# A change to a kernel

A Trainium2 kernel in raw Bass. Each change is traced through the code before it is run; then its result is given, and at the end why.

## The inputs

From the reference program:

~~~python
kernel_name = 'mk_gnn_preln_d1_gnn_r8_719f78'
~~~

The reference program's inputs, by name, type and shape:

~~~text
x: float32 [12500, 128]
src: int32 [212500]
dst: int32 [212500]
edge_attr_128: float32 [212500, 128]
edge_weight1: float32 [212500, 1]
L0_gnn_Wq: float32 [128, 128]
L0_gnn_bq: float32 [128]
L0_gnn_Wk: float32 [128, 128]
L0_gnn_bk: float32 [128]
L0_gnn_Wv: float32 [128, 128]
L0_gnn_bv: float32 [128]
L0_gnn_Wo: float32 [128, 128]
L0_gnn_bo: float32 [128]
L0_gnn_lam: float32 []
~~~

## The kernel

This version passes the check below. Parts that the changes do not touch are left out, as marked.

~~~python
import itertools
from contextlib import ExitStack
import concourse.bass as bass
from concourse import mybir
ALU = mybir.AluOpType
ACT = mybir.ActivationFunctionType
AX_X = mybir.AxisListType.X
F32 = mybir.dt.float32
I32 = mybir.dt.int32
BF16 = mybir.dt.bfloat16
P = 128
N, E, F = 12500, 212500, 128
H, D = 8, 16
SCALE = 1.0 / D ** 0.5
EPS = 1e-5
SLOPE = 0.1
NT = -(-N // P)
NPAD = P * NT
HALF = NT // 14
NSTEP = NT // HALF
NCH = -(-E // (P * P))
T = NCH * P
EPAD = P * T
SUP = 16
NSUP = P // SUP
GRP = 4
NG = SUP // GRP
QUAD = 4
RING = 2 * NG
RST = 4
A = 3
CH = A * H
W1 = P + 1
ROW = 3 * CH
BIG = 2.0 ** 100
NN = NT + 1
NCOL = NCH * NSUP
NQUAD = NCOL // QUAD
NGRP = NCOL * NG
LB = 11
NB = NN // LB
NEARLY = 7
NBUF = 5
BUF = tuple(m % NBUF for m in range(NB))
PLACED = NEARLY * LB - 1
TINY = 2.0 ** -63
WIDE = (HALF,) * (NSTEP - 1) + (5, HALF - 5)
FROM = tuple(sum(WIDE[:k]) for k in range(len(WIDE)))
assert NCOL >= NN and NB * LB == NN and NB % 2 and NCOL % QUAD == 0 and SUP * H == P
def need(eng, sem, n):
    if not isinstance(n, int) or n > 0:
        eng.wait_ge(sem, n)
def gnn_kernel(nc, x, idx, dst_rows, dst_prev, dst_first, tile_first, ea, dist, wqvT, bqv, wkT, bk, woT, bo, lam,
               ident_in, iota_in, ramp_in, node_in, heads_in, out):
    q_tab = nc.dram_tensor("q_tab", (NPAD + P, F), F32, kind="Internal").ap()
    near_tab = nc.dram_tensor("near_tab", (NSUP, NCH, SUP, P), BF16, kind="Internal").ap()
    v_tab = nc.dram_tensor("v_tab", (NPAD, F), F32, kind="Internal").ap()
    pa_tab = nc.dram_tensor("pa_tab", (P, NCH, (A + 1) * W1), F32, kind="Internal").ap()
    state = nc.dram_tensor("state", (EPAD, ROW), F32, kind="Internal").ap()
# ... lines 60 to 64 left out
    with ExitStack() as ctx:
        def sb(name, shape, dt=F32):
            return ctx.enter_context(nc.sbuf_tensor(name, shape, dt))
        def sem(name):
            return ctx.enter_context(nc.semaphore(name))
# ... lines 70 to 100 left out
        def count(dve, m):
            dve.wait_ge(rows_in[BUF[m]], 16 * LB * (BUF[:m].count(BUF[m]) + 1))
            need(dve, rows_used, m)
            nc.vector.tensor_tensor(le[:, :, :], rows_i[:, BUF[m], :].rearrange("p (l i) -> p l i", i=P),
                                    nid[:, m * LB:(m + 1) * LB].unsqueeze(2).to_broadcast([P, LB, P]), ALU.is_le
                                    ).then_inc(le_ready, 1)
            dve.wait_ge(le_ready, m + 1)
            nc.vector.tensor_reduce(cnt[:, m * LB:(m + 1) * LB], le[:, :, :], AX_X, ALU.add).then_inc(rows_used, 1)
        def fetch_rows(pool, m, tile_i):
            if BUF[m] in BUF[:m]:
                pool.wait_ge(rows_used, max(k for k in range(m) if BUF[k] == BUF[m]) + 1)
            pool.sem_inc(rows_turns, 1)
            for j in range(LB):
                pool.indirect_dma_start(out=rows_i[:, BUF[m], j * P:(j + 1) * P], out_offset=None, in_=dst_rows,
                                        in_offset=bass.IndirectOffsetOnAxis(
                                            ap=tile_i[:, m * LB + j:m * LB + j + 1], axis=0)
                                        ).then_inc(rows_in[BUF[m]], 16)
        def fetch_sources(pool, q, g):
            for j in range(GRP):
                r = (NG * q + g) % RING
                pool.indirect_dma_start(out=qsrc[:, r, j, :], out_offset=None, in_=q_tab,
                                        in_offset=bass.IndirectOffsetOnAxis(
                                            ap=idx_sb[:, q, g * GRP + j:g * GRP + j + 1], axis=0)
                                        ).then_inc(q_in[r], 16)
        def fetch_results(pool, k):
            for j in range(WIDE[k]):
                at = FROM[k] + j + 1
                pool.indirect_dma_start(out=st[:, k % RST, j, :], out_offset=None, in_=state,
                                        in_offset=bass.IndirectOffsetOnAxis(ap=last_i[:, at:at + 1], axis=0)
                                        ).then_inc(st_in[k % RST], 16)
        block = ctx.enter_context(nc.Block())
# ... lines 132 to 134 left out
def node_pass(nc, env):
# ... lines 136 to 143 left out
    NLOAD = 9
    PARTS = (range(0, HALF // 2 + 1), range(HALF // 2 + 1, HALF))
    with ExitStack() as ctx:
        def sb(name, shape, dt=F32):
            return ctx.enter_context(nc.sbuf_tensor(name, shape, dt))
        def psum(name, shape):
            return ctx.enter_context(nc.psum_tensor(name, shape, F32))
# ... lines 151 to 183 left out
        at_f = sb("at_f", [P, 3])
        pa = sb("pa", [P, NCH, 2, W1])
        pen = pa[:, :, 0, 1:W1]
        att = pa[:, :, 1, 1:W1]
        bits = rows_i[:, 0:2, :].rearrange("p b n -> p (b n)").bitcast(BF16)
        at_row = bits[:, 0:T].rearrange("p (c n) -> p c n", n=P)
# ... lines 190 to 192 left out
        def by_chunk(tile):
            return tile.rearrange("p (c i) -> p c i", i=P)
# ... lines 195 to 233 left out
        def _(sp):
            def load(k, b):
                need(sp, stat_step, k - 1)
                sp.dma_start(xs[:, bass.ds(k * HALF, HALF), :].rearrange("p t f -> p (t f)"),
                             x_v[:, bass.ds(k * HALF * F, HALF * F)]).then_inc(x_in[b], 16)
            def store(k, b):
                sp.wait_ge(qv_copied, 2 * k + 2)
                sp.dma_start(q_v[:, bass.ds(k * HALF * F, HALF * F)], qs[:, b, :, :]).then_inc(q_out[b], 16)
                sp.dma_start(v_v[:, bass.ds(k * HALF * F, HALF * F)], vs[:, b, :, :]).then_inc(v_out[b], 16)
            sp.dma_start(first_i[:, :], dst_first.rearrange("o (p c) -> (o p) c", c=NCH)).then_inc(first_in, 16)
            sp.dma_start(ramp[:, :], env["ramp_in"].to_broadcast([P, P])).then_inc(first_in, 16)
# ... lines 245 to 264 left out
            sp.wait_ge(near_ready, 1)
            for a in range(NSUP):
                sp.dma_start(near_tab.rearrange("a c m i -> a m c i")[a], near[a * SUP:(a + 1) * SUP, :, :]
                             ).then_inc(near_out, 16)
        @block.scalar
        def _(act):
# ... lines 271 to 279 left out
            def spread(k, b):
                act.wait_ge(mv_ready, k + 1)
                nc.scalar.activation(sd[:, bass.ds(k * HALF, HALF)], mv[:, b, :, 1], ACT.Sqrt,
                                     bias=eps_sb[:, 0:1]).then_inc(sd_ready, 1)
            def norm_relu(k, b):
                act.wait_ge(nmr_ready, k + 1)
                for j in range(HALF):
                    n = bass.ds(k * HALF + j, 1)
                    h = nc.scalar.activation(hb[:, b, j, :], xs[:, n, :].rearrange("p o f -> p (o f)"), ACT.Relu,
                                             bias=nmr[:, n], scale=rstd[:, n])
                h.then_inc(h_ready, 1)
            def copy_turned(k, b):
                act.wait_ge(hT_ready, k + 1)
                need(act, qv_ready, 2 * k - 2)
                nc.scalar.copy(hT[:, b, :, :], hT_ps[:, b, 0:HALF, :]).then_inc(hT_copied, 1)
            act.wait_ge(made, 1)
            spread(0, 0)
# ... lines 297 to 303 left out
            def pair(w):
                copy_turned(2 * w - 1, 1)
                spread(2 * w + 2, 0)
                norm_relu(2 * w + 1, 1)
                copy_turned(2 * w, 0)
                spread(2 * w + 3, 1)
                norm_relu(2 * w + 2, 0)
# ... lines 311 to 318 left out
            for a in range(A - 1):
                act.dma_start(pa_tab[:, :, a * W1:(a + 1) * W1], pa[:, :, 0, :]).then_inc(pa_out, 16)
            act.wait_ge(clipped_ready, 1)
            nc.scalar.activation(clipped[:, :], clipped[:, :], ACT.Ln).then_inc(ln_ready, 1)
            act.wait_ge(ln_ready, 1)
            nc.scalar.activation(power[:, :], clipped[:, :], ACT.Exp, scale=lam_sb[:, 0:1]).then_inc(power_ready, 1)
            act.wait_ge(pa_ready, 1)
            act.dma_start(pa_tab[:, :, (A - 1) * W1:], pa[:, :, :, :].rearrange("p c k i -> p c (k i)")
                          ).then_inc(pa_out, 16)
        @block.tensor
        def _(pe):
            def turn(k, b):
                pe.wait_ge(h_ready, k + 1)
                need(pe, hT_copied, k - 1)
                for j in range(HALF):
                    t = nc.tensor.transpose(hT_ps[:, b, j, :], hb[:, b, j, :], ident[:, :])
                t.then_inc(hT_ready, 1)
            def project(k, b):
                pe.wait_ge(hT_copied, k + 1)
                for part, tiles in enumerate(PARTS):
                    need(pe, qv_copied, 2 * k - 1 + part)
                    for j in tiles:
                        m = nc.tensor.matmul(qv_ps[:, j, :], hT[:, b, j, :], wqv_sb[:, :], start=True, stop=True)
                    m.then_inc(qv_ready, 1)
# ... lines 343 to 360 left out
        def _(pool):
            nc.gpsimd.memset(pa[:, :, 0, 0:1], -BIG).then_inc(pa_heads, 1)
            nc.gpsimd.memset(pa[:, :, 1, 0:1], 0.0).then_inc(pa_heads, 1)
            pool.wait_ge(tiles_ready, 2)
            for m in range(NEARLY):
                fetch_rows(pool, m, tile_i)
        @block.vector
        def _(dve):
# ... lines 369 to 373 left out
                def against(n, tile):
                    return ramp[:, 0:n].unsqueeze(1).to_broadcast([P, NCH, n]), tile.unsqueeze(2).to_broadcast([P, NCH, n])
# ... lines 376 to 390 left out
            def take_tiles():
                dve.wait_ge(tiles_counted, 1)
                nc.vector.tensor_scalar(tile_f[:, :], tiles_ps, -1.0, 0.0, ALU.add, ALU.max).then_inc(tiles_ready, 1)
                dve.wait_ge(tiles_ready, 1)
                nc.vector.tensor_copy(tile_i[:, :], tile_f[:, :]).then_inc(tiles_ready, 1)
            def normalise(k, b):
                dve.wait_ge(sd_ready, k + 1)
                n = bass.ds(k * HALF, HALF)
                nc.vector.reciprocal(rstd[:, n], sd[:, n]).then_inc(rstd_ready, 1)
                dve.wait_ge(rstd_ready, k + 1)
                nc.vector.scalar_tensor_tensor(out=nmr[:, n], in0=mv[:, b, :, 0], scalar=-1.0, in1=rstd[:, n],
                                               op0=ALU.mult, op1=ALU.mult).then_inc(nmr_ready, 1)
            def node_stats(k, w, b):
                dve.wait_ge(x_in[b], 16 * (w + 1))
                for j in range(HALF):
                    s = nc.vector.bn_stats(stats[:, b, j, :],
                                           xs[:, bass.ds(k * HALF + j, 1), :].rearrange("p o f -> p (o f)"))
                s.then_inc(stat_step, 1)
                dve.wait_ge(stat_step, k + 1)
                need(dve, nmr_ready, k - 1)
                dve.sem_inc(dve_turns, 1)
                for j in range(HALF):
                    a = nc.vector.bn_aggr(mv[:, b, j, :], stats[:, b, j, :])
                a.then_inc(mv_ready, 1)
            def take_qv(k, w, b):
                need(dve, q_out[b], 16 * w)
                need(dve, v_out[b], 16 * w)
                for part, tiles in enumerate(PARTS):
                    dve.wait_ge(qv_ready, 2 * k + 1 + part)
                    j0, j1 = tiles[0], tiles[-1] + 1
                    for o, c0 in ((qs, 0), (vs, F)):
                        c = nc.vector.tensor_tensor(o[:, b, j0:j1, :], qv_ps[:, j0:j1, c0:c0 + F],
                                                    bqv_sb[:, None, c0:c0 + F].to_broadcast([P, j1 - j0, F]),
                                                    ALU.add)
                    c.then_inc(qv_copied, 1)
            def pair(w, ahead):
                for b in range(2):
                    k = 2 * w + b
                    if ahead > b:
                        node_stats(k + 3, w + 1 + b, 1 - b)
                    if ahead >= b:
                        normalise(k + 2, b)
                    take_qv(k, w, b)
            def marks():
# ... lines 435 to 438 left out
                dve.wait_ge(step, 3)
                nc.vector.tensor_scalar(pen, by_chunk(same[:, :]), -1.0, BIG, ALU.add, ALU.mult).then_inc(pen_ready, 1)
                nc.vector.tensor_tensor(near[:, :, :], by_chunk(dst_i[:, 0, :]),
                                        dst_i[:, 0, ::P].unsqueeze(2).to_broadcast([P, NCH, P]), ALU.subtract
                                        ).then_inc(near_ready, 1)
                dve.wait_ge(dist_in, 16)
                dve.wait_ge(pen_ready, 1)
                nc.vector.tensor_scalar(keep[:, :], dist_sb[:, :], TINY, lam0[:, 0:1], ALU.is_ge, ALU.max
                                        ).then_inc(step, 1)
                dve.wait_ge(step, 4)
                nc.vector.tensor_scalar(clipped[:, :], dist_sb[:, :], TINY, None, ALU.max).then_inc(clipped_ready, 1)
                nc.vector.tensor_tensor(mine, dst_i[:, 0, :], nfirst[:, 1:2].to_broadcast([P, T]), ALU.is_equal
                                        ).then_inc(step, 1)
# ... lines 452 to 458 left out
                dve.wait_ge(step, 9)
                nc.vector.scalar_tensor_tensor(out=whole_pen[:, :], in0=nfirst[:, 2:3], scalar=BIG, in1=cont_pen[:, :],
                                               op0=ALU.mult, op1=ALU.add).then_inc(step, 1)
                nc.vector.tensor_copy(at_i[:, 0:1], nfirst[:, 3:4]).then_inc(step, 1)
                dve.wait_ge(step, 11)
                nc.vector.tensor_scalar(at_i[:, 1:2], at_i[:, 0:1], P - 1, None, ALU.bitwise_and).then_inc(step, 1)
                dve.wait_ge(step, 12)
                nc.vector.tensor_copy(at_f[:, 0:1], at_i[:, 1:2]).then_inc(step, 1)
                dve.wait_ge(step, 13)
                nc.vector.tensor_tensor(at_f[:, 1:2], nfirst[:, 3:4], at_f[:, 0:1], ALU.subtract).then_inc(step, 1)
                nc.vector.scalar_tensor_tensor(out=at_f[:, 2:3], in0=at_f[:, 0:1], scalar=float(SUP),
                                               in1=nid[:, NCOL:NCOL + 1], op0=ALU.mult, op1=ALU.add).then_inc(step, 1)
                dve.wait_ge(step, 15)
                nc.vector.scalar_tensor_tensor(out=at_f[:, 0:1], in0=at_f[:, 1:2], scalar=float(P), in1=at_f[:, 2:3],
                                               op0=ALU.mult, op1=ALU.add).then_inc(step, 1)
                dve.wait_ge(step, 16)
                nc.vector.tensor_copy(fix_i[:, :], at_f[:, 0:1]).then_inc(step, 1)
            mark_tiles()
            node_stats(0, 0, 0)
            take_tiles()
            node_stats(1, 0, 1)
            normalise(0, 0)
            node_stats(2, 1, 0)
            normalise(1, 1)
            dve.wait_ge(consts, 16 * NLOAD)
            nc.vector.tensor_scalar(lam0[:, :], lam_sb[:, :], 0.0, None, ALU.is_le).then_inc(step, 1)
            pair(0, 2)
            for w in range(1, NSTEP // 2):
                pair(w, min(2, 2 * (NSTEP // 2 - 1 - w) - 1))
                if w == 3 or w == 4:
                    count(dve, w - 3)
            marks()
            dve.wait_ge(step, 17)
            dve.wait_ge(power_ready, 1)
            nc.vector.tensor_tensor(att, by_chunk(power[:, :]), by_chunk(keep[:, :]), ALU.mult).then_inc(pa_ready, 1)
        def nodes_done(eng):
            eng.wait_ge(h_ready, NSTEP)
            eng.wait_ge(hT_copied, NSTEP)
            eng.wait_ge(qv_copied, 2 * NSTEP)
            eng.wait_ge(pa_ready, 1)
            for b in range(2):
                eng.wait_ge(q_out[b], 16 * (NSTEP // 2))
                eng.wait_ge(v_out[b], 16 * (NSTEP // 2))
            eng.wait_ge(zeros_out, 16)
            eng.wait_ge(near_out, 16 * NSUP)
            eng.wait_ge(pa_out, 16 * A)
        return nodes_done
def edge_pass(nc, env):
    ident, wk_sb, bk_col, heads, node_col, nid, tile_f, cnt = (env[k] for k in (
        "ident", "wk_sb", "bk_col", "heads", "node_col", "nid", "tile_f", "cnt"))
    bases, last_i, has, fix_i, whole_pen, cont_pen = (env[k] for k in (
        "bases", "last_i", "has", "fix_i", "whole_pen", "cont_pen"))
    idx_sb, idx_in, count, qsrc, q_in, tile_i, fetch_rows, fetch_sources, fetch_results = (env[k] for k in (
        "idx_sb", "idx_in", "count", "qsrc", "q_in", "tile_i", "fetch_rows", "fetch_sources", "fetch_results"))
    q_tab, idx, ea, state, state_u, near_tab, pa_tab, dst_rows = (env[k] for k in (
        "q_tab", "idx", "ea", "state", "state_u", "near_tab", "pa_tab", "dst_rows"))
    with ExitStack() as ctx:
        def sb(name, shape, dt=F32):
            return ctx.enter_context(nc.sbuf_tensor(name, shape, dt))
        def psum(name, shape):
            return ctx.enter_context(nc.psum_tensor(name, shape, F32))
        sem = env["sem"]
        ea_sb = sb("ea_sb", [P, QUAD, SUP * P])
        near_sb = sb("near_sb", [P, QUAD, SUP, P], BF16)
        picked = sb("picked", [P, 2])
        pa_sb = sb("pa_sb", [P, QUAD, A + 1, W1])
        window = sb("window", [P, RING, GRP, F])
        onehot = sb("onehot", [P, 2, GRP * P])
        kq = sb("kq", [P, 2, 2, GRP * P])
        prod = sb("prod", [P, 2, A, GRP * P])
        terms = sb("terms", [P, 2, A, W1])
        sums = sb("sums", [P, 2, 3, A, W1])
        diffs = sb("diffs", [P, 2, A, W1])
        shifted = sb("shifted", [P, A, P])
        held = sb("held", [P, NSUP, 3, A])
        rows = sb("rows", [P, 2, SUP, ROW])
        last_f = sb("last_f", [P, NN])
        edge_i = sb("edge_i", [P, 4, NT], I32)
        edge_f = sb("edge_f", [P, 8, NT])
        ends_rows = sb("ends_rows", [P, 3, CH])
        flat = window[0:CH, :, :, :].rearrange("p g j f -> p (g j f)")
        def part_of(at, k, n):
            return flat[:, at:at + k * n].rearrange("p (k n) -> p k n", k=k)
        ends = part_of(0, 5, P)
        open_ = part_of(5 * P, 3, W1)
        diff, fac, scaled = (part_of(5 * P + 3 * W1 + 2 * P * k, 2, P) for k in range(3))
        carry_t = onehot[0:CH, 0, 0:3 * P].rearrange("p (k n) -> p k n", k=3)
        pens = sb("pens", [P, 2, CH])
        carry = sb("carry", [P, 3, CH])
        fix = sb("fix", [P, 3, CH])
        best = sb("best", [P, CH])
        cdiff = sb("cdiff", [P, 2, CH])
        cfac = sb("cfac", [P, 2, CH])
        part = sb("part", [P, 2, 2, CH])
        fixed = sb("fixed", [P, 3, CH])
        k_ps = psum("k_ps", [P, 2, GRP * P])
        qd_ps = psum("qd_ps", [P, GRP * P])
        qs_ps = psum("qs_ps", [P, 2, GRP * P])
        max_ps = psum("max_ps", [P, A, W1])
        lg_ps = psum("lg_ps", [P, A, W1])
        t_ps = psum("t_ps", [P, 4 * P])
        near_in = [sem(f"near_in{q}") for q in range(QUAD)]
        ea_in = [sem(f"ea_in{q}") for q in range(QUAD)]
        pa_in = [sem(f"pa_in{q}") for q in range(QUAD)]
        window_in = [sem(f"window_in{r}") for r in range(RING)]
        onehot_ready = sem("onehot_ready")
        k_ready = sem("k_ready")
        k_copied = sem("k_copied")
        qd_ready = sem("qd_ready")
        qd_copied = sem("qd_copied")
        qs_turned = sem("qs_turned")
        kd_ready = sem("kd_ready")
        prods_ready = sem("prods_ready")
        heads_summed = sem("heads_summed")
        logits_used = sem("logits_used")
        held_ready = sem("held_ready")
        terms_ready = sem("terms_ready")
        max_ready = sem("max_ready")
        max_copied = sem("max_copied")
        shift_ready = sem("shift_ready")
        diffs_ready = sem("diffs_ready")
        exps_ready = sem("exps_ready")
        weighted_ready = sem("weighted_ready")
        sums_ready = sem("sums_ready")
        sums_turned = sem("sums_turned")
        rows_ready = sem("rows_ready")
        rows_out = [sem("rows_out0"), sem("rows_out1")]
        ones_ready = sem("ones_ready")
        pool_turns = sem("pool_turns1")
        step = sem("tile_step")
        edge_step = sem("edge_step")
        ends_in = sem("ends_in")
        fix_in = sem("fix_in")
        fix_out = sem("fix_out")
        pens_ready = sem("pens_ready")
        ends_turned = sem("ends_turned")
        join_step = sem("join_step")
# ... lines 596 to 603 left out
        def over_units(eng, unit):
            for q in range(QUAD):
                unit(0, q)
            with eng.Fori(1, NQUAD - 1) as h:
                for q in range(QUAD):
                    unit(h, q)
            for q in range(QUAD):
                unit(NQUAD - 1, q)
        def exists(h, q, m):
            return not (isinstance(h, int) and not 0 <= NG * (QUAD * h + q) + m < NGRP)
        def is_last(h, q):
            return isinstance(h, int) and QUAD * h + q == NCOL - 1
        def slot(q, m):
            return (NG * q + m) % RING, (NG * q + m) // RING
        def scanned(h, q):
            return None if isinstance(h, int) and QUAD * h + q < 1 else QUAD * h + q - 1
        @block.sync
        def _(sp):
            env["nodes_done"](sp)
            sp.wait_ge(env["bases_in"], 16)
            def unit(h, q):
                u = QUAD * h + q
                if not isinstance(h, int) or h > 0:
                    sp.wait_ge(qs_turned, NG * (u - QUAD + 1))
                    sp.dma_start(idx_sb[:, q, :], idx[bass.ds(u, 1), :, :].rearrange("a p n -> (a p) n")
                                 ).then_inc(idx_in[q], 16)
                need(sp, onehot_ready, NG * (u - QUAD + 1))
                sp.dma_start(near_sb[:, q, :, :].rearrange("p m i -> p (m i)"),
                             near_tab[bass.ds(u % NSUP, 1), bass.ds(u // NSUP, 1), :, :].rearrange(
                                 "a c m i -> (a c) (m i)").to_broadcast([P, SUP * P])).then_inc(near_in[q], 16)
                need(sp, k_ready, NG * (u - QUAD + 1))
                sp.dma_start(ea_sb[:, q, :], ea[bass.ds(u, 1), :, :].rearrange("a p n -> (a p) n")
                             ).then_inc(ea_in[q], 16)
                for g in range(NG):
                    r, _ = slot(q, g)
                    _, base = nc.values_load_multi_w_load_instructions(
                        bases[0:1, bass.ds(u * SUP + g * GRP, GRP)], engines=(mybir.EngineType.SP,),
                        min_val=0, max_val=N, skip_runtime_bounds_check_because="dst is a node's number")
                    need(sp, qd_ready, NG * u + g - RING + 1)
                    for j in range(GRP):
                        sp.dma_start(window[:, r, j, :], q_tab[bass.ds(base[j], P), :]).then_inc(window_in[r], 16)
                need(sp, weighted_ready, u - QUAD + 1)
                sp.dma_start(pa_sb[:, q, :, :].rearrange("p k i -> p (k i)"),
                             pa_tab[bass.ds(u % NSUP * SUP, SUP), bass.ds(u // NSUP, 1), :].to_broadcast(
                                 [SUP, H, (A + 1) * W1])).then_inc(pa_in[q], 16)
            over_units(sp, unit)
            for b in range(2):
                sp.wait_ge(rows_out[b], 16 * (NCOL // 2))
            sp.dma_start(ends_rows[:, :, :].rearrange("p k c -> p (k c)"), state_u[NCOL - NSUP:NCOL, P - 1, :, :]
                         ).then_inc(ends_in, 16)
            sp.wait_ge(ends_in, 16)
        @block.gpsimd
        def _(pool):
            def unit(h, q):
                u = QUAD * h + q
                pool.wait_ge(idx_in[q], 16 * (h + 1))
                for g in range(NG):
                    need(pool, qs_turned, NG * u + g - RING + 1)
                    pool.sem_inc(pool_turns, 1)
                    fetch_sources(pool, q, g)
# ... lines 664 to 670 left out
            pool.indirect_dma_start(out=fix[:, :, :].rearrange("p k c -> p (k c)"), out_offset=None, in_=state,
                                    in_offset=bass.IndirectOffsetOnAxis(ap=fix_i[:, 0:1], axis=0)
                                    ).then_inc(fix_in, 16)
            fetch_rows(pool, NB - 1, tile_i)
            pool.wait_ge(fixed_ready, 1)
            pool.indirect_dma_start(out=state, out_offset=bass.IndirectOffsetOnAxis(ap=fix_i[:, 0:1], axis=0),
                                    in_=fixed[:, :, :].rearrange("p k c -> p (k c)"), in_offset=None
                                    ).then_inc(fix_out, 16)
# ... lines 679 to 685 left out
        def _(pe):
            def sums_of_heads(h, q, m):
                n = NG * (QUAD * h + q) + m
                g = m % NG
                pe.wait_ge(prods_ready, n + 1)
                if g == 0:
                    need(pe, logits_used, QUAD * h + q + m // NG)
                for j in range(GRP):
                    t = nc.tensor.matmul(lg_ps[2 * SUP * j:2 * SUP * (j + 1), :, 1:W1], heads[:, g, :],
                                         prod[:, m % 2, :, j * P:(j + 1) * P], start=g == 0, stop=g == NG - 1)
                t.then_inc(heads_summed, 1)
            def keys(h, q, m):
                n = NG * (QUAD * h + q) + m
                p, g = (q + m // NG) % QUAD, m % NG
                if g == 0:
                    pe.wait_ge(ea_in[p], 16 * (h + (q + m // NG) // QUAD + 1))
                need(pe, kd_ready, n - 1)
                nc.tensor.matmul(k_ps[:, m % 2, :], wk_sb[:, :], ea_sb[:, p, g * GRP * P:(g + 1) * GRP * P],
                                 start=True, stop=True).then_inc(k_ready, 1)
            def pick(h, q, m):
                n = NG * (QUAD * h + q) + m
                r, w = slot(q, m)
                pe.wait_ge(window_in[r], 16 * GRP * (2 * h + w + 1))
                need(pe, qd_copied, n)
                pe.wait_ge(onehot_ready, n + 1)
                for j in range(GRP):
                    at = slice(j * P, (j + 1) * P)
                    t = nc.tensor.matmul(qd_ps[:, at], window[:, r, j, :], onehot[:, m % 2, at], start=True, stop=True)
                t.then_inc(qd_ready, 1)
            def turn(h, q, m):
                n = NG * (QUAD * h + q) + m
                r, w = slot(q, m)
                need(pe, prods_ready, n - 1)
                pe.wait_ge(q_in[r], 16 * GRP * (2 * h + w + 1))
                for j in range(GRP):
                    t = nc.tensor.transpose(qs_ps[:, m % 2, j * P:(j + 1) * P], qsrc[:, r, j, :], ident[:, :])
                t.then_inc(qs_turned, 1)
            def turn_sums(v, b, k):
                if k == 0:
                    pe.wait_ge(max_copied, v + 1)
                else:
                    pe.wait_ge(sums_ready, v + 1)
                need(pe, rows_ready, 3 * v + k)
                for a in range(A):
                    t = nc.tensor.transpose(t_ps[:, a * P:(a + 1) * P], sums[:, b, k, a, 1:W1],
                                            ident[:, :])
                t.then_inc(sums_turned, 1)
            def unit(h, q):
                v = scanned(h, q)
                for g in range(NG):
                    if exists(h, q, g + 1):
                        pick(h, q, g + 1)
                        keys(h, q, g + 1)
                    if is_last(h, q) and g == NG - 1:
                        for k in range(3):
                            turn_sums(NCOL - 2, 0, k)
                    if exists(h, q, g - 1) and g != 1:
                        sums_of_heads(h, q, g - 1)
                    if g < 3 and v is not None and (not isinstance(v, int) or v > 0):
                        turn_sums(v - 1, q % 2, g)
                    if exists(h, q, g + 1):
                        turn(h, q, g + 1)
                    if g == 1:
                        sums_of_heads(h, q, g - 1)
            env["nodes_done"](pe)
            keys(0, 0, 0)
            pick(0, 0, 0)
            turn(0, 0, 0)
            over_units(pe, unit)
            sums_of_heads(NQUAD, 0, -1)
            for k in range(3):
                turn_sums(NCOL - 1, 1, k)
            pe.wait_ge(ends_in, 16)
            pe.wait_ge(pens_ready, 2)
            for k in range(3):
                nc.tensor.transpose(k_ps[0:CH, 0, k * P:(k + 1) * P], ends_rows[:, k, :], ident[:, :])
            for k in range(2):
                t = nc.tensor.transpose(qd_ps[0:CH, k * P:(k + 1) * P], pens[:, k, :], ident[:, :])
            t.then_inc(ends_turned, 1)
            pe.wait_ge(carry_ready, 3)
            for k in range(3):
                t = nc.tensor.transpose(qs_ps[:, 0, k * CH:(k + 1) * CH], carry_t[:, k, :], ident[0:CH, 0:CH])
            t.then_inc(carry_turned, 1)
        @block.scalar
        def _(act):
            def take_k(h, q, m):
                n = NG * (QUAD * h + q) + m
                act.wait_ge(k_ready, n + 1)
                need(act, prods_ready, n - 1)
                nc.scalar.activation(kq[:, m % 2, 0, :], k_ps[:, m % 2, :], ACT.Identity, bias=bk_col[:, 0:1]
                                     ).then_inc(k_copied, 1)
            def take_qd(h, q, m):
                n = NG * (QUAD * h + q) + m
                act.wait_ge(qd_ready, n + 1)
                nc.scalar.copy(kq[:, m % 2, 1, :], qd_ps[:, :]).then_inc(qd_copied, 1)
            def seed(v):
                act.wait_ge(heads_summed, NG * (v + 1))
                need(act, held_ready, v - 1)
                nc.scalar.copy(lg_ps[:, :, 0], held[:, bass.ds(v % NSUP, 1), 0, :].rearrange("p s a -> p (s a)"))
                need(act, sums_ready, v)
                nc.scalar.copy(terms[:, 0:2, :, 0], held[:, bass.ds(v % NSUP, 1), 1:3, :].rearrange(
                    "p s k a -> p (s k) a")).then_inc(terms_ready, 1)
            def take_max(v, b):
                act.wait_ge(max_ready, v + 1)
                nc.scalar.copy(sums[:, b, 0, :, :], max_ps[:, :, :]).then_inc(max_copied, 1)
            def exps(v):
                act.wait_ge(diffs_ready, v + 1)
                nc.scalar.activation(terms[:, 0, :, 1:W1], diffs[:, 1, :, 1:W1], ACT.Exp, scale=SCALE)
                nc.scalar.activation(max_ps[:, :, :], diffs[:, 0, :, :], ACT.Exp, scale=SCALE).then_inc(exps_ready, 1)
            def take_rows(v, b, k):
                act.wait_ge(sums_turned, 3 * v + k + 1)
                if k == 0:
                    need(act, rows_out[b], 16 * (v // 2))
                nc.scalar.copy(rows[:, b, :, k * CH:(k + 1) * CH].rearrange("p r (a h) -> p a r h", a=A),
                               t_ps[:, 0:A * P].rearrange("p (a r h) -> p a r h", a=A, h=H)
                               ).then_inc(rows_ready, 1)
            def hold(v, b):
                nc.scalar.copy(held[:, bass.ds(v % NSUP, 1), :, :].rearrange("p s k a -> p (s k) a"),
                               sums[:, b, :, :, P]).then_inc(held_ready, 1)
            def store(v, b):
                act.wait_ge(rows_ready, 3 * (v + 1))
                act.dma_start(state_u[bass.ds(v, 1), :, :, :].rearrange("u p r k -> (u p) (r k)"),
                              rows[:, b, :, :].rearrange("p r k -> p (r k)")).then_inc(rows_out[b], 16)
            def finish_unit(v, b):
                take_rows(v, b, 2)
                hold(v, b)
                store(v, b)
            def unit(h, q):
                v = scanned(h, q)
                for g in range(NG):
                    if exists(h, q, g + 1):
                        take_qd(h, q, g + 1)
                        take_k(h, q, g + 1)
                    done = v is not None and (not isinstance(v, int) or v > 0)
                    if g == 0 and v is not None:
                        seed(v)
                    if g < 2 and done:
                        take_rows(v - 1, q % 2, g)
                    if g == 0 and v is not None:
                        take_max(v, 1 - q % 2)
                    if g == 2 and done:
                        finish_unit(v - 1, q % 2)
                    if g == 2 and v is not None:
                        exps(v)
                    if is_last(h, q) and g == NG - 1:
                        take_rows(NCOL - 2, 0, 0)
                        take_rows(NCOL - 2, 0, 1)
                        finish_unit(NCOL - 2, 0)
            env["nodes_done"](act)
            act.wait_ge(ones_ready, 3)
            take_k(0, 0, 0)
            take_qd(0, 0, 0)
            over_units(act, unit)
            seed(NCOL - 1)
            take_max(NCOL - 1, 1)
            take_rows(NCOL - 1, 1, 0)
            exps(NCOL - 1)
            take_rows(NCOL - 1, 1, 1)
            finish_unit(NCOL - 1, 1)
            act.wait_ge(diff_ready, 1)
            nc.scalar.activation(fac, diff, ACT.Exp, scale=SCALE).then_inc(fac_ready, 1)
            act.wait_ge(cdiff_ready, 1)
            nc.scalar.activation(cfac[:, :, :], cdiff[:, :, :], ACT.Exp, scale=SCALE).then_inc(cfac_ready, 1)
            for b in range(2):
                act.wait_ge(rows_out[b], 16 * (NCOL // 2))
        @block.vector
        def _(dve):
            env["nodes_done"](dve)
            nc.vector.memset(held[:, :, 0, :], -BIG).then_inc(ones_ready, 1)
            nc.vector.memset(held[:, :, 1:3, :], 0.0).then_inc(ones_ready, 1)
            nc.vector.memset(diffs[:, 0, :, 0:1], -BIG).then_inc(ones_ready, 1)
            def pick_mask(h, q, m):
                n = NG * (QUAD * h + q) + m
                p, g = (q + m // NG) % QUAD, m % NG
                if g == 0:
                    dve.wait_ge(near_in[p], 16 * (h + (q + m // NG) // QUAD + 1))
                need(dve, qd_ready, n - 1)
                nc.vector.tensor_scalar(onehot[:, m % 2, :].rearrange("p (j i) -> p j i", j=GRP),
                                        near_sb[:, p, :, :].rearrange("p (j g) i -> p g j i", g=NG)[:, g, :, :],
                                        node_col[:, 0:1], None, ALU.is_equal, ALU.add, accum_out=picked[:, m % 2:m % 2 + 1]
                                        ).then_inc(onehot_ready, 1)
            def products(h, q, g):
                n = NG * (QUAD * h + q) + g
                dve.wait_ge(k_copied, n + 1)
                dve.wait_ge(qd_copied, n + 1)
                need(dve, heads_summed, n - 1)
                nc.vector.scalar_tensor_tensor(out=prod[:, g % 2, 2, :], in0=k_ps[:, g % 2, :], scalar=bk_col[:, 0:1],
                                               in1=kq[:, g % 2, 1, :], op0=ALU.add, op1=ALU.mult
                                               ).then_inc(kd_ready, 1)
                dve.wait_ge(qs_turned, n + 1)
                nc.vector.tensor_tensor(prod[:, g % 2, 0:2, :],
                                        qs_ps[:, g % 2, :].unsqueeze(1).to_broadcast([P, 2, GRP * P]),
                                        kq[:, g % 2, :, :], ALU.mult).then_inc(prods_ready, 1)
            def running_max(v, p, n, b):
                dve.wait_ge(terms_ready, v + 1)
                dve.wait_ge(pa_in[p], 16 * n)
                need(dve, sums_turned, 3 * (v - 1))
                need(dve, held_ready, v - 1)
                pen = pa_sb[:, p, 0:A, :]
                nc.vector.tensor_tensor_scan(max_ps[:, :, :].rearrange("p a i -> p (a i)"),
                                             pen.rearrange("p a i -> p (a i)"),
                                             lg_ps[:, :, :].rearrange("p a i -> p (a i)"), -BIG, ALU.add, ALU.max
                                             ).then_inc(max_ready, 1)
                dve.wait_ge(max_copied, v + 1)
                nc.vector.tensor_tensor(diffs[:, 1, :, 1:W1], lg_ps[:, :, 1:W1], sums[:, b, 0, :, 1:W1], ALU.subtract
                                        ).then_inc(logits_used, 1)
                nc.vector.tensor_tensor(shifted[:, :, :], max_ps[:, :, 0:P],
                                        pen[:, :, 1:W1], ALU.add).then_inc(shift_ready, 1)
                dve.wait_ge(shift_ready, v + 1)
                nc.vector.tensor_tensor(diffs[:, 0, :, 1:W1], shifted[:, :, :], max_ps[:, :, 1:W1], ALU.subtract
                                        ).then_inc(diffs_ready, 1)
            def running_sums(v, p, b):
                dve.wait_ge(exps_ready, v + 1)
                nc.vector.tensor_tensor(terms[:, 1, :, 1:W1], terms[:, 0, :, 1:W1],
                                        pa_sb[:, p, A, 1:W1].unsqueeze(1).to_broadcast([P, A, P]), ALU.mult
                                        ).then_inc(weighted_ready, 1)
                dve.wait_ge(weighted_ready, v + 1)
                for k in (1, 2):
                    s = nc.vector.tensor_tensor_scan(sums[:, b, k, :, :].rearrange("p a i -> p (a i)"),
                                                     max_ps[:, :, :].rearrange("p a i -> p (a i)"),
                                                     terms[:, k - 1, :, :].rearrange("p a i -> p (a i)"), 0.0,
                                                     ALU.mult, ALU.add)
                s.then_inc(sums_ready, 1)
            def unit(h, q):
                v = scanned(h, q)
                p, n = (q - 1) % QUAD, h + (q + QUAD - 1) // QUAD
                early = isinstance(h, int) and h == 0
                for g in range(NG):
                    if is_last(h, q) and g == 3:
                        running_sums(v, p, 1 - q % 2)
                    products(h, q, g)
                    if early and (g == 2 or q == QUAD - 1 and g == 1):
                        count(dve, 2 + q + (q == QUAD - 1 and g == 2))
                    if early and q == QUAD - 1 and g == 2:
                        dve.wait_ge(env["rows_used"], NEARLY)
                        place(0, PLACED, 0)
                    if exists(h, q, g + 2):
                        pick_mask(h, q, g + 2)
                    if g == 0 and v is not None:
                        running_max(v, p, n, 1 - q % 2)
                    if g == 3 and v is not None and not is_last(h, q):
                        running_sums(v, p, 1 - q % 2)
            def join_ends():
                dve.wait_ge(ends_turned, 1)
                nc.vector.tensor_copy(ends[:, 0:3, :], k_ps[0:CH, 0, 0:3 * P].rearrange("p (k n) -> p k n", k=3))
                nc.vector.tensor_copy(ends[:, 3:5, :], qd_ps[0:CH, 0:2 * P].rearrange("p (k n) -> p k n", k=2)
                                      ).then_inc(join_step, 1)
                dve.wait_ge(join_step, 1)
                nc.vector.tensor_tensor_scan(open_[:, 0, 1:W1], ends[:, 3, :], ends[:, 0, :], -BIG, ALU.add, ALU.max
                                             ).then_inc(join_step, 1)
                dve.wait_ge(join_step, 2)
                nc.vector.tensor_tensor(diff[:, 0, :], open_[:, 0, 0:P], ends[:, 3, :], ALU.add
                                        ).then_inc(join_step, 1)
                nc.vector.tensor_tensor(diff[:, 1, :], ends[:, 0, :], open_[:, 0, 1:W1], ALU.subtract)
                dve.wait_ge(join_step, 3)
                nc.vector.tensor_tensor(diff[:, 0, :], diff[:, 0, :], open_[:, 0, 1:W1], ALU.subtract
                                        ).then_inc(diff_ready, 1)
                dve.wait_ge(fac_ready, 1)
                for k in range(2):
                    m = nc.vector.tensor_tensor(scaled[:, k, :], ends[:, 1 + k, :], fac[:, 1, :], ALU.mult)
                m.then_inc(join_step, 1)
                dve.wait_ge(join_step, 4)
                for k in range(2):
                    m = nc.vector.tensor_tensor_scan(open_[:, 1 + k, 1:W1], fac[:, 0, :], scaled[:, k, :], 0.0,
                                                     ALU.mult, ALU.add)
                m.then_inc(join_step, 1)
                dve.wait_ge(join_step, 5)
                nc.vector.tensor_tensor(carry_t[:, 0, :], open_[:, 0, 0:P], ends[:, 4, :], ALU.add
                                        ).then_inc(carry_ready, 1)
                for k in (1, 2):
                    nc.vector.tensor_copy(carry_t[:, k, :], open_[:, k, 0:P]).then_inc(carry_ready, 1)
# ... lines 957 to 959 left out
            def join_fix():
                dve.wait_ge(join_step, 6)
                dve.wait_ge(fix_in, 16)
                nc.vector.tensor_tensor(best[:, :], carry[:, 0, :], fix[:, 0, :], ALU.max).then_inc(join_step, 1)
                dve.wait_ge(join_step, 7)
                nc.vector.tensor_tensor(cdiff[:, 0, :], carry[:, 0, :], best[:, :], ALU.subtract)
                nc.vector.tensor_tensor(cdiff[:, 1, :], fix[:, 0, :], best[:, :], ALU.subtract
                                        ).then_inc(cdiff_ready, 1)
                dve.wait_ge(cfac_ready, 1)
# ... lines 969 to 976 left out
            def place(m0, m1, done):
# ... lines 978 to 984 left out
                at, low, tile, row, over, four, left, sofar = n
                nc.vector.tensor_scalar(at, last_f[:, m0 + 1:m1 + 1], -1.0, 0.0, ALU.add, ALU.max
                                        ).then_inc(edge_step, 1)
                dve.wait_ge(edge_step, done + 1)
# ... lines 989 to 993 left out
                dve.wait_ge(edge_step, done + 4)
                nc.vector.tensor_tensor(tile, at, low, ALU.subtract).then_inc(edge_step, 1)
                dve.wait_ge(edge_step, done + 5)
                nc.vector.tensor_scalar(row, tile, 1.0 / (P * NCH), 0.5 / NCH - 0.5, ALU.mult, ALU.add
# ... lines 998 to 1019 left out
                dve.wait_ge(edge_step, done + 16)
                nc.vector.tensor_tensor(sofar, sofar, four, ALU.subtract).then_inc(edge_step, 1)
                dve.wait_ge(edge_step, done + 17)
                nc.vector.scalar_tensor_tensor(out=four, in0=low, scalar=float(SUP), in1=four, op0=ALU.mult,
# ... lines 1024 to 1035 left out
            nc.vector.tensor_copy(pens[:, 1, :], cont_pen[:, 0:1].to_broadcast([P, CH])).then_inc(pens_ready, 1)
            nc.vector.memset(open_[:, 0, 0:1], -BIG)
            nc.vector.memset(open_[:, 1:3, 0:1], 0.0)
            dve.wait_ge(heads_summed, NGRP)
# ... lines 1040 to 1046 left out
        def edges_done(eng):
            for b in range(2):
                eng.wait_ge(rows_out[b], 16 * (NCOL // 2))
            eng.wait_ge(carry_turned, 1)
            eng.wait_ge(cfac_ready, 1)
            eng.wait_ge(fix_out, 16)
            eng.wait_ge(edge_step, 40)
        return edges_done
def out_pass(nc, env):
    ident, has, x_v, v_v, out_v, st, st_in, fetch_results = (env[k] for k in (
        "ident", "has", "x_v", "v_v", "out_v", "st", "st_in", "fetch_results"))
    with ExitStack() as ctx:
        def sb(name, shape, dt=F32):
            return ctx.enter_context(nc.sbuf_tensor(name, shape, dt))
        def psum(name, shape):
            return ctx.enter_context(nc.psum_tensor(name, shape, F32))
# ... lines 1063 to 1092 left out
        NS = len(WIDE)
        def tiles(k):
            return (k * HALF, HALF) if not isinstance(k, int) else (FROM[k], WIDE[k])
        def columns(k):
            at, n = tiles(k)
            return bass.ds(at * F, n * F)
        @block.sync
        def _(sp):
            env["edges_done"](sp)
            sp.dma_start(wo_sb[:, :], env["woT"]).then_inc(wo_in, 16)
            for j in range(GRP):
                sp.dma_start(bo_sb[:, j, :], env["bo"]).then_inc(wo_in, 16)
            for k in range(NS):
                r, n = k % RST, WIDE[k]
                need(sp, res_ready, k - RST + 1)
                sp.dma_start(vs[:, r, 0:n, :], v_v[:, columns(k)]).then_inc(in_sem[r], 16)
                sp.dma_start(xs[:, r, 0:n, :], x_v[:, columns(k)]).then_inc(in_sem[r], 16)
        @block.gpsimd
        def _(pool):
            for k in range(RST, NS):
                pool.wait_ge(step[1], k - RST + 1)
                pool.sem_inc(pool_turns, 1)
                fetch_results(pool, k)
        @block.tensor
        def _(pe):
            def turn(k, b):
                pe.wait_ge(hv_ready, k + 1)
                for j in range(tiles(k)[1]):
                    t = nc.tensor.transpose(hT_ps[:, b, j, :], hv[:, b, j, :], ident[:, :])
                t.then_inc(hvT_ready, 1)
            def project(k, b):
                need(pe, res_ready, k - 1)
                wide = tiles(k)[1]
                for j in range(0, wide, GRP):
                    n = min(GRP, wide - j)
                    nc.tensor.matmul(z_ps[:, b, j:j + n, :], ones[:, :], bo_sb[:, 0:n, :], start=True, stop=False)
                pe.wait_ge(hvT_copied, k + 1)
                for j in range(wide):
                    m = nc.tensor.matmul(z_ps[:, b, j, :], hvT[:, b, j, :], wo_sb[:, :], start=False,
                                         stop=j in (GRP - 1, wide - 1))
                m.then_inc(z_ready, 1)
# ... lines 1134 to 1148 left out
        def _(act):
            def copy(k, b):
                act.wait_ge(hvT_ready, k + 1)
                n = tiles(k)[1]
                nc.scalar.copy(hvT[:, b, 0:n, :], hT_ps[:, b, 0:n, :]).then_inc(hvT_copied, 1)
            def store(k, b):
                act.wait_ge(res_ready, k + 1)
                act.dma_start(out_v[:, columns(k)], res[:, b, 0:tiles(k)[1], :]).then_inc(res_out[b], 16)
            def take_z(k, b):
                act.wait_ge(z_ready, k + 1)
                need(act, res_ready, k - 1)
                n = tiles(k)[1]
                nc.scalar.copy(z[:, b, 0:n, :], z_ps[:, b, 0:n, :]).then_inc(z_copied, 1)
            env["edges_done"](act)
            copy(0, 0)
            copy(1, 1)
            take_z(0, 0)
            with act.Fori(1, NS // 2 - 1) as w:
                copy(2 * w, 0)
                take_z(2 * w - 1, 1)
                store(2 * w - 2, 0)
                copy(2 * w + 1, 1)
                take_z(2 * w, 0)
                store(2 * w - 1, 1)
            for k in range(2 * (NS // 2 - 1), NS):
                copy(k, k % 2)
                take_z(k - 1, (k - 1) % 2)
                store(k - 2, k % 2)
# ... lines 1177 to 1182 left out
        def _(dve):
            def scores(k, w, b):
# ... lines 1185 to 1196 left out
                nc.vector.tensor_tensor(score_m[:, b, 0:n, :], score[:, 0:n, :],
                                        has[:, bass.ds(at, n)].unsqueeze(2).to_broadcast([P, n, H]),
                                        ALU.mult).then_inc(step[3], 1)
                dve.wait_ge(step[3], k + 1)
# ... lines 1201 to 1206 left out
            def finish(k, w, b):
                n = tiles(k)[1]
                dve.wait_ge(z_copied, k + 1)
                nc.vector.scalar_tensor_tensor(out=z_ps[:, b, 0:n, :], in0=z_ps[:, b, 0:n, :], scalar=SLOPE,
                                               in1=z[:, b, 0:n, :], op0=ALU.mult, op1=ALU.max).then_inc(y_step, 1)
                dve.wait_ge(y_step, k + 1)
                need(dve, res_out[b], 16 * w)
                nc.vector.tensor_tensor(res[:, b, 0:n, :], z_ps[:, b, 0:n, :], xs[:, k % RST, 0:n, :], ALU.add
                                        ).then_inc(res_ready, 1)
# ... lines 1216 to 1225 left out
def kernel(**inputs):
# ... lines 1227 to 1230 left out
    def padded(a, rows, value):
        tail = np.full((rows - a.shape[0],) + a.shape[1:], value, a.dtype)
        return np.concatenate([a, tail])
# ... lines 1234 to 1236 left out
    before = np.concatenate([np.full(1, -1, dst.dtype), dst[:-1]])
    at = np.arange(P)
    def by_unit(a):
        return a.reshape((NSUP, GRP, NG, NCH, P) + a.shape[1:])
    ea = by_unit(padded(g["edge_attr_128"], EPAD, 0)).transpose(3, 0, 5, 2, 1, 4)
    arrays = {
# ... lines 1243 to 1247 left out
        "tile_first": by_unit(dst)[..., 0].transpose(3, 0, 2, 1).reshape(1, T),
        "ea": ea.reshape(NCH * NSUP, F, SUP * P),
        "dist": padded(g["edge_weight1"], EPAD, 1).reshape(P, T),
        "wqvT": np.concatenate([g["L0_gnn_Wq"].T, g["L0_gnn_Wv"].T], axis=1),
# ... lines 1252 to 1267 left out
    for name, a in arrays.items():
        a = np.ascontiguousarray(a)
        feeds[f"in_{name}"] = a
        args.append(nc.dram_tensor(f"in_{name}", a.shape, mybir.dt.from_np(a.dtype), kind="ExternalInput").ap())
    args.append(nc.dram_tensor("out_0", (NPAD, F), F32, kind="ExternalOutput").ap())
# ... lines 1273 to 1276 left out
~~~

## The check

Each version is built for the chip and then run in the instruction-level simulator with its race detector on. The run must end, and the outputs must be finite and agree with the reference within bounds. A version can fail by a data race, a semaphore race, a deadlock, NaN or inf, wrong values, a read of memory that it has not written, or a refusal by the build. The simulator fills memory that was never written with NaN and refuses most reads of bytes that still belong to an earlier tile.

## Change 1, to the kernel above

~~~diff
--- before.py
+++ after.py
@@ -527,6 +527,7 @@
         kq = sb("kq", [P, 2, 2, GRP * P])
         prod = sb("prod", [P, 2, A, GRP * P])
         terms = sb("terms", [P, 2, A, W1])
+        logits = sb("logits", [P, A, W1])
         sums = sb("sums", [P, 2, 3, A, W1])
         diffs = sb("diffs", [P, 2, A, W1])
         shifted = sb("shifted", [P, A, P])
@@ -780,8 +781,9 @@
                 nc.scalar.copy(kq[:, m % 2, 1, :], qd_ps[:, :]).then_inc(qd_copied, 1)
             def seed(v):
                 act.wait_ge(heads_summed, NG * (v + 1))
+                nc.scalar.copy(logits[:, :, 1:W1], lg_ps[:, :, 1:W1]).then_inc(logits_used, 1)
                 need(act, held_ready, v - 1)
-                nc.scalar.copy(lg_ps[:, :, 0], held[:, bass.ds(v % NSUP, 1), 0, :].rearrange("p s a -> p (s a)"))
+                nc.scalar.copy(logits[:, :, 0], held[:, bass.ds(v % NSUP, 1), 0, :].rearrange("p s a -> p (s a)"))
                 need(act, sums_ready, v)
                 nc.scalar.copy(terms[:, 0:2, :, 0], held[:, bass.ds(v % NSUP, 1), 1:3, :].rearrange(
                     "p s k a -> p (s k) a")).then_inc(terms_ready, 1)
@@ -884,11 +886,10 @@
                 pen = pa_sb[:, p, 0:A, :]
                 nc.vector.tensor_tensor_scan(max_ps[:, :, :].rearrange("p a i -> p (a i)"),
                                              pen.rearrange("p a i -> p (a i)"),
-                                             lg_ps[:, :, :].rearrange("p a i -> p (a i)"), -BIG, ALU.add, ALU.max
+                                             logits[:, :, :].rearrange("p a i -> p (a i)"), -BIG, ALU.add, ALU.max
                                              ).then_inc(max_ready, 1)
                 dve.wait_ge(max_copied, v + 1)
-                nc.vector.tensor_tensor(diffs[:, 1, :, 1:W1], lg_ps[:, :, 1:W1], sums[:, b, 0, :, 1:W1], ALU.subtract
-                                        ).then_inc(logits_used, 1)
+                nc.vector.tensor_tensor(diffs[:, 1, :, 1:W1], logits[:, :, 1:W1], max_ps[:, :, 1:W1], ALU.subtract)
                 nc.vector.tensor_tensor(shifted[:, :, :], max_ps[:, :, 0:P],
                                         pen[:, :, 1:W1], ALU.add).then_inc(shift_ready, 1)
                 dve.wait_ge(shift_ready, v + 1)
~~~

### Trace

1. The diff by hunk.
- Hunk 1 adds SBUF tensor `logits` [P, A, W1], fp32, single-buffered.
- Hunk 2, ScalarE `seed(v)`: a new copy `lg_ps[:, :, 1:W1]` to `logits`, incrementing `logits_used`; the held maximum now goes to `logits[:, :, 0]` instead of `lg_ps` column 0.
- Hunk 3, VectorE `running_max`: the scan reads `logits`; `diffs[:, 1]` is `logits` minus `max_ps` instead of `lg_ps` minus `sums[:, b, 0]`, and no longer increments `logits_used`.

2. Space. `logits` adds 3·129·4 = 1548 bytes per partition. The large edge tensors (`ea_sb` 32768, `near_sb` 16384, `window` 16384, `prod` 12288, `sums` 9288, `rows` 9216, `pa_sb` 8256, `kq` 8192 and the small ones) come to about 130 KB. The declarations of the shared tensors are left out, so the full total cannot be formed; the growth is small. PSUM is unchanged.

3. Operand rules. The new copy reads one PSUM tensor on ScalarE and writes SBUF fp32. The scan has `pen` and `logits` in SBUF, both starting at partition 0, so they share a quadrant. The subtract has one SBUF and one PSUM input; the Trainium skill's PSUM page allows VectorE at most one PSUM tensor input. The sizes are [P, 3, 128] on both sides. All are legal.

4. Is every byte of `logits` written before the scan? Columns 1 to 128 come from the new copy and column 0 from the held copy, for all three `a` and all 128 partitions. The scan follows `dve.wait_ge(terms_ready, v + 1)`, and `terms_ready` is raised by the next ScalarE copy in the same `seed`. The ScalarE queue is strict FIFO, and each of these copies streams through that one engine ahead of the incrementing one. For v = 0, the wait for 1 covers both writes.

5. Can `seed(v)` overwrite `logits` while VectorE still reads v-1? ScalarE's unit u runs `seed(u-1)` at g = 0 and `exps(u-1)` at g = 2. Thus before `seed(1)` in unit 2 comes `exps(0)` in unit 1, with `act.wait_ge(diffs_ready, 1)`. VectorE raises `diffs_ready` after the scan, the `diffs[:, 1]` subtract, the `shifted` add and its `shift_ready` wait. For middle v = 40, `exps(39)` waited for 40. In the tail, `seed(NCOL - 1)` follows `exps(NCOL - 2)` from the last unit. The single buffer is protected by `act.wait_ge(diffs_ready, v + 1)`.

6. `lg_ps` reuse. TensorE, at g = 0 of unit u, has `need(pe, logits_used, QUAD * h + q + m // NG)`, i.e. u. `seed(u-1)` makes the count u, one per unit as before. For u = 1 it is `seed(0)` giving 1, attached to the read itself. The only remaining reader of `lg_ps` is that copy, and nothing printed writes its column 0, so VectorE is out of the bank. The copy itself starts after `heads_summed >= NG*(v+1)`, so all four groups have landed. No bank overlap remains.

7. Could moving the increment make a cycle? `seed(u-1)` waits for 4u sums; TensorE issues the last of them at g = 0 of unit u, before `sums_of_heads(h, q, 0)` at g = 1. The latter needs `seed(u-1)`, whose preceding ScalarE work is `take_qd` and `take_k` of group 1, fed by `pick` and `keys` issued at TensorE's g = 0. Nothing there needs group 0's head sum. At u = 0 the need is 0. The end is `seed(NCOL - 1)` after TensorE's `sums_of_heads(NQUAD, 0, -1)`. No cycle.

8. Did TensorE lose an ordering when `logits_used` stopped meaning "VectorE done"? Its `t_ps` writes have `rows_ready`, its `qs_ps` writes have `prods_ready`, its `k_ps` writes have `kd_ready`, and its reads of `sums` have `max_copied` and `sums_ready`. None uses `logits_used`. Only ScalarE increments it now, so no mixed producers exist.

9. `max_ps` as the subtrahend. The scan writes it, `take_max` waits for `max_ready`, and VectorE then waits for `max_copied`. That orders the read after both the scan and ScalarE's read of the bank. `exps` overwrites `max_ps` only after `diffs_ready`. The values equal the copied `sums[:, b, 0]`, so the result is the same.

10. Does `exps` still see `diffs[:, 1]`? That subtract now carries no increment. `exps` waits on `diffs_ready`, never on `logits_used`; it comes two VectorE instructions later, behind a `shift_ready` wait. The ordering is as strong as it was.

11. Lines of `join_ends` and the VectorE tail are partly left out, and no verdict rests on them. The riskiest new access is ScalarE's overwrite of single-buffered `logits`, closed by the `diffs_ready` wait in the preceding `exps`. The forecast is a pass.

Verdict before the run: it passes the check (chance of passing: 91 in 100).

### Result

The version passed the check. It also gave the right result on a Trainium2 chip.

## Why change 1 passed

A near version failed with a data race:

~~~text
PsumBankConflict: PSUM bank conflict (core 0): Activation READ(max_ps) and the earlier DVE READ(max_ps) both use PSUM bank 5, partitions 0-31, and nothing orders them: the earlier instruction is DVE instruction #343 and engine Activation is only synchronized with DVE instructions through #341.
Prior Instruction I-6129 : DVE TensorTensor out=[dt.float32@shifted_set:[[384, 128], [1, 384]]] in=[dt.float32@max_ps_set:[[387, 128], [129, 3], [1, 128]], dt.float32@pa_sb_set+1:[[2064, 128], [129, 3], [1, 128]]] op=AluOpType.add  update:S[shift_ready]++1
[cut]
~~~

From that version to this one:

~~~diff
--- before.py
+++ after.py
@@ -889,5 +889,5 @@
                                              logits[:, :, :].rearrange("p a i -> p (a i)"), -BIG, ALU.add, ALU.max
                                              ).then_inc(max_ready, 1)
-                dve.wait_ge(max_ready, v + 1)
+                dve.wait_ge(max_copied, v + 1)
                 nc.vector.tensor_tensor(diffs[:, 1, :, 1:W1], logits[:, :, 1:W1], max_ps[:, :, 1:W1], ALU.subtract)
                 nc.vector.tensor_tensor(shifted[:, :, :], max_ps[:, :, 0:P],
~~~

The closest spot is `max_ps` after the scan. Two engines then want the bank: ScalarE in `take_max`, which copies `max_ps` to `sums[:, b, 0]`, and VectorE, whose rewritten subtract now reads `max_ps[:, :, 1:W1]` and whose `shifted` add reads `max_ps[:, :, 0:P]`. By data alone the subtract no longer needs `take_max`, since it stopped reading `sums`. The kept line `dve.wait_ge(max_copied, v + 1)` still makes both VectorE reads follow the ScalarE read. Later, `exps` overwrites `max_ps` only after `act.wait_ge(diffs_ready, v + 1)`.

The near version waited there on `max_ready`, which VectorE's own scan raises. Its message names an Activation read of `max_ps`, likely `take_max`, against DVE #343, the `shifted` add (I-6129), in bank 5, partitions 0-31, ordered only through #341, likely the scan. Both accesses are reads, so neither changes what `max_ps` holds; but the Trainium skill's PSUM page says that two colliding reads raise an error on the chip and mostly return wrong data. The rule that two engines may not use one bank and quadrant unordered, reads against reads included, comes from the message and from the Trainium skill's PSUM page.

The new `logits` buffer holds by `terms_ready` before the scan and by `diffs_ready` before the next `seed`.

The trace in hindsight. The forecast was right. Step 9 decided it: it puts VectorE's new `max_ps` read "after both the scan and ScalarE's read of the bank", exactly the order that the near version lacked. Step 11 ranks the `logits` overwrite as riskiest; the near run shows the `max_copied` wait to be the exposed place. Recounted: 1548 bytes for `logits`, 4u head sums before `seed(u-1)`, a `logits_used` need of u for group 0, and `diffs_ready` 40 before `seed(40)`. Step 2's total remained open because shared tensors are left out; the accepted build settles that space sufficed. The pass, on the simulator and on the chip, also agrees with steps 5 to 7 on reuse and the absence of a cycle.

To carry over. When a VectorE operand moves from an SBUF copy to the PSUM tensor it was copied from, check that VectorE still waits for the ScalarE copy to finish, because two reads of one bank and quadrant also need an order.
